# A change to a kernel

A Trainium2 kernel in raw Bass. Each change is traced through the code before it is run; then its result is given, and at the end why.

## The inputs

From the reference program:

~~~python
kernel_name = 'mk_xattn_seq_d2_seqx_r2_630cf9'
~~~

The reference program's inputs, by name, type and shape:

~~~text
x: float32 [32, 224, 512]
ctx_512: float32 [32, 750, 256]
L0_xattn_Wq: float32 [512, 512]
L0_xattn_bq: float32 [512]
L0_xattn_Wk: float32 [256, 512]
L0_xattn_bk: float32 [512]
L0_xattn_Wv: float32 [256, 512]
L0_xattn_bv: float32 [512]
L0_xattn_gamma: float32 [512]
L0_xattn_beta: float32 [512]
L1_xattn_Wq: float32 [512, 512]
L1_xattn_bq: float32 [512]
L1_xattn_Wk: float32 [256, 512]
L1_xattn_bk: float32 [512]
L1_xattn_Wv: float32 [256, 512]
L1_xattn_bv: float32 [512]
L1_xattn_gamma: float32 [512]
L1_xattn_beta: float32 [512]
~~~

## The kernel

This version passes the check below. Parts that the changes do not touch are left out, as marked.

~~~python
from contextlib import ExitStack
import concourse.bass as bass
from concourse import mybir
ALU = mybir.AluOpType
ACT = mybir.ActivationFunctionType
F32 = mybir.dt.float32
F32R = mybir.dt.float32r
LAYERS = 2
EPS = 1e-6
LOOP_TURNS = 2
LOOP_UNITS = 2 * LOOP_TURNS
R_HALF = 1
# ... lines 13 to 15 left out
def make_schedule(batches):
# ... lines 17 to 21 left out
    class Unit:
# ... lines 23 to 32 left out
        def first(self):
# ... lines 34 to 37 left out
        def n(self, d=0, m=1, add=0):
            if self.j is None:
                return m * count(self.u + d) + add
            return self.j * (LOOP_UNITS * m) + (m * (self.u + d) + add)
# ... lines 42 to 56 left out
def build_xattn(nc, x, ctx, weights, out):
    B, T, E = x.shape
    _, M, L = ctx.shape
    P = 128
    TP, TH = T // 2, 2
    MC = 6
    MP = M // MC
    EC, LC = E // P, L // P
    HALF = MC // 2
# ... lines 66 to 72 left out
    with ExitStack() as stack:
# ... lines 74 to 77 left out
        def sem(name):
            return stack.enter_context(nc.semaphore(name))
# ... lines 80 to 83 left out
        c_col = sb("c_col", [P, LAYERS, LC + 1])
# ... lines 85 to 90 left out
        bk_col = sb("bk_col", [P, LAYERS, EC])
        bq_sum = sb("bq_sum", [P, EC])
        bq_row = sb("bq_row", [P, E])
        bk_row = sb("bk_row", [P, E])
        ident = sb("ident", [P, P])
        ones = sb("ones", [P, 2])
# ... lines 97 to 100 left out
        raw = sb("raw", [P, 2, MC, L])
# ... lines 102 to 118 left out
        probs = sb("probs", [P, 4, MC, T])
        psum3 = sb("psum3", [P, HALF, T])
        psum_all = sb("psum_all", [P, T])
        oT_hi = sb("oT_hi", [P, LC, T], F32R)
        oT_lo = sb("oT_lo", [P, LC, T], F32R)
        y = sb("y", [P, 2, TH, E])
        z = sb("z", [P, LAYERS, TH, E])
        bn = sb("bn", [P, 2, TH, 6])
        mv = sb("mv", [P, 2, TH, 2])
        ve = sb("ve", [P, 2, TH])
        rstd = sb("rstd", [P, 2, TH])
        nmr = sb("nmr", [P, 2, TH])
        Wq_raw = [y[:, :, :, :].rearrange("p a h e -> p (a h) e"), Wq_next[:, :, :]]
        WqT = y_out[:, :, :, :].rearrange("p a h e -> p (a h) e")
        Wk_raw = [x1[:, 0, :, :], Wk_next[:, :, :]]
        Wv_raw = [x1[:, 1, :, :], Wv_next[:, :, :]]
        WkT = probs[:, 1, :, :].rearrange("p c t -> p (c t)")[:, 0:EC * (L + 1)].rearrange("p (f l) -> p f l", f=EC)
        score_bank = [bank("score_bank0"), bank("score_bank1")]
        t_bank = [bank("t_bank0"), bank("t_bank1")]
        oq_bank = [bank("oq_bank0"), bank("oq_bank1")]
        pv_bank = [bank("pv_bank0"), bank("pv_bank1")]
        r_psum = oq_bank[R_HALF][0:TP, T:T + TH]
# ... lines 141 to 143 left out
        k_loaded = [sem("k_loaded0"), sem("k_loaded1")]
        v_loaded = [sem("v_loaded0"), sem("v_loaded1")]
        b_loaded = [sem("b_loaded0"), sem("b_loaded1")]
        rows_loaded = [sem("rows_loaded0"), sem("rows_loaded1")]
        bv_loaded = sem("bv_loaded")
        wT_ready = sem("wT_ready")
# ... lines 150 to 162 stand in the diff
        x_loaded = [sem("x_loaded0"), sem("x_loaded1")]
        xb_loaded = sem("xb_loaded")
        cb_loaded = sem("cb_loaded")
        raw_loaded = [[sem("raw_loaded00"), sem("raw_loaded01")], [sem("raw_loaded10"), sem("raw_loaded11")]]
# ... lines 167 to 175 left out
        dot_done = sem("dot_done")
# ... lines 177 to 182 left out
        smax_done = sem("smax_done")
        exp_done = sem("exp_done")
        rsum_done = sem("rsum_done")
        probs_done = sem("probs_done")
        psum3_done = sem("psum3_done")
        psum1_done = sem("psum1_done")
        psum_done = sem("psum_done")
        o_ready = sem("o_ready")
# ... lines 191 to 212 left out
        def turns(eng, turn, first=FIRST):
# ... lines 214 to 234 left out
        def is_last(u):
            return u.j is None and u.u == LAST
# ... lines 237 to 240 left out
        fold_bank = [score_bank + pv_bank, [score_bank[1], score_bank[0]] + pv_bank]
# ... lines 242 to 244 left out
        a0, a1, a2, b0 = Unit(0), Unit(2), Unit(4), Unit(3)
# ... lines 246 to 252 left out
        def _(sp):
            def load_q(l):
                W = weights[l]
                Wq = W["Wq"].rearrange("(c p) f -> p c f", p=P)
                for half in range(2):
                    cols = slice(half * E // 2, (half + 1) * E // 2)
                    sp.dma_start(Wq_raw[l][:, :, cols], Wq[:, :, cols]).then_inc(q_loaded[l][half], 16)
            def load_k(l):
                W = weights[l]
                sp.dma_start(Wk_raw[l], W["Wk"].rearrange("(c p) f -> p c f", p=P)).then_inc(k_loaded[l], 16)
            def load_v(l):
                sp.dma_start(Wv_raw[l], weights[l]["Wv"].rearrange("(c p) e -> p c e", p=P)).then_inc(v_loaded[l], 16)
            def load_rows(l):
                W = weights[l]
                sp.dma_start(bv_row[:, l, :], W["bv"].partition_broadcast(P)).then_inc(rows_loaded[l], 16)
                sp.dma_start(gamma_row[:, l, :], W["gamma"].partition_broadcast(P)).then_inc(rows_loaded[l], 16)
                sp.dma_start(beta_row[:, l, :], W["beta"].partition_broadcast(P)).then_inc(rows_loaded[l], 16)
            def load_x(u):
# ... lines 271 to 275 left out
                sp.dma_start(x0[0:TP, u.slot], x[u.batch()].rearrange("(h p) e -> p h e", h=TH)).then_inc(x_loaded[u.slot], 16)
# ... lines 277 to 298 left out
            def load_ctx(u, l):
                if not u.real:
                    return
                if u.past(-4):
                    sp.wait_ge(o_ready, u.n(-1, 2, l - 1))
# ... lines 304 to 306 left out
                sp.dma_start(raw[0:MP, u.slot, :, cols], src[:, :, cols]).then_inc(raw_loaded[u.slot][l], 16)
# ... lines 308 to 320 left out
            def load_first_ctx():
                src = ctx[0].rearrange("(c p) l -> p c l", c=MC)
                for half in range(2):
                    of = slice(half * HALF, (half + 1) * HALF)
                    sp.dma_start(raw[0:MP, 0, of, :], src[:, of, :]).then_inc(raw_loaded[0][half], 16)
# ... lines 326 to 355 left out
        def _(pe):
            def transpose_weights(l, part):
                b = weight_bank[l][part]
                if part in (0, EC // 2):
                    pe.wait_ge(q_loaded[l][part // (EC // 2)], 16)
                elif part == EC:
                    pe.wait_ge(k_loaded[l], 16)
                if l == 0 and part >= EC:
                    pe.wait_ge(WqT_done, part - EC + 1)
                elif l and part == 0:
                    pe.wait_ge(w_done, 1)
                elif l and part < EC:
                    pe.wait_ge(smax_done, (0, 0, 4, 6)[part])
                elif l and part == EC:
                    pe.wait_ge(d_done, 1)
                if part < EC:
                    for e in range(EC):
                        ins = nc.tensor.transpose(b[:, e * P:(e + 1) * P], Wq_raw[l][:, e, part * P:(part + 1) * P], ident[:, :])
                else:
                    for f in range(2):
                        for c in range(LC):
                            at = f * L + c * P
                            ff = 2 * (part - EC) + f
                            ins = nc.tensor.transpose(b[:, at:at + P], Wk_raw[l][:, c, ff * P:(ff + 1) * P], ident[:, :])
                ins.then_inc(wT_ready, 1)
            def fold_weights(l, e):
                if e == 0:
                    pe.wait_ge(WqT_done, EC * (l + 1))
                    pe.wait_ge(WkT_done, 3 * (l + 1))
                    if l:
                        pe.wait_ge(bq_done, EC)
                if l and e >= 2:
                    pe.wait_ge(y_done, e - 1)
                b = fold_bank[l][e]
                for f in range(EC):
# ... lines 391 to 409 stand in the diff
                for e in range(EC):
                    ins = nc.tensor.transpose(b[:, e * P:(e + 1) * P], w_col[:, e:e + 1].to_broadcast([P, P]), ident[:, :])
                ins.then_inc(w_ready, 1)
            def transpose_first_x():
                pe.wait_ge(x_loaded[0], 16)
                for g in range(2):
                    for e in range(2):
                        for h in range(TH):
                            ee = 2 * g + e
                            ins = nc.tensor.transpose(first_x(g)[:, e, h * TP:(h + 1) * TP], x0[0:TP, 0, h, ee * P:(ee + 1) * P],
                                                      ident[0:TP, 0:TP])
                    ins.then_inc(x_turned, 1)
            def transpose_first_ctx(p):
# ... lines 423 to 426 left out
                for l in range(LC):
                    for c in range(2):
                        ins = nc.tensor.transpose(first_ctx(p)[:, l, c * MP:(c + 1) * MP], raw[0:MP, 0, 2 * p + c, l * P:(l + 1) * P],
                                                  ident[0:MP, 0:MP])
                ins.then_inc(ctx_turned, first_pieces[p])
            def transpose_x(u, g):
# ... lines 433 to 441 left out
                for e in range(2):
                    for h in range(TH):
                        at = e * T + h * TP
                        ee = 2 * g + e
                        ins = nc.tensor.transpose(b[:, at:at + TP], x_in(u, h)[:, ee * P:(ee + 1) * P],
                                                  ident[0:TP, 0:TP])
                ins.then_inc(xT_ready, 1)
            def spread_d(u):
                if not u.real:
                    return
                pe.wait_ge(dot_done, u.n(m=2))
# ... lines 453 to 459 left out
                for h in range(TH):
                    ins = nc.tensor.transpose(b[:, h * TP:(h + 1) * TP], d_col[0:TP, h:h + 1].to_broadcast([TP, P]),
                                              ident[0:TP, 0:TP])
                ins.then_inc(d_ready, 1)
            def q_product(u, l):
                if not u.real:
                    return
                if u.first and l == 0:
                    pe.wait_ge(A_lo_done, EC * (u.layer + 1))
                if u.first and u.layer == 0:
                    pe.wait_ge(ctxT_lo_done, PIECES_OF_PAIR[l])
                if u.past(-2):
                    pe.wait_ge(oT_lo_done, u.n(-2, 2, l - 1))
                    if l == R_HALF:
                        pe.wait_ge(resid_done, u.n(-2, 2))
                o = oq_bank[l][:, 0:T]
                for e in range(EC):
                    if l == 0 and e % 2 == 0:
                        pe.wait_ge(xT_hi_done, u.n(m=2, add=e // 2 - 1))
                    nc.tensor.matmul(o, A_hi[:, u.layer, e, l * P:(l + 1) * P], xT_hi[:, u.par, e, :], start=(e == 0), stop=False)
                    nc.tensor.matmul(o, A_lo[:, u.layer, e, l * P:(l + 1) * P], xT_hi[:, u.par, e, :], start=False, stop=False)
                for e in range(EC):
                    if l == 0 and e % 2 == 0:
                        pe.wait_ge(xT_lo_done, u.n(m=2, add=e // 2 - 1))
                    ins = nc.tensor.matmul(o, A_hi[:, u.layer, e, l * P:(l + 1) * P], xT_lo[:, u.par, e, :],
                                           start=False, stop=(e == EC - 1))
                ins.then_inc(q_ready, 1)
            def score_product(u, p):
# ... lines 488 to 492 left out
                if u.past(-1) or p == 2:
                    pe.wait_ge(smax_done, u.n(m=6, add=2 * p - 8))
                b = score_bank[(u.pair0() + p) % 2]
                for c in range(2):
# ... lines 497 to 503 left out
                    for l in range(LC):
                        if p == 0 and c == 0:
                            pe.wait_ge(qT_lo_done, u.n(m=2, add=l - 1))
                        ins = nc.tensor.matmul(o, cT_hi[:, u.slot, l, cols], qT_lo[:, l, :], start=False, stop=(l == LC - 1))
                ins.then_inc(s_ready, 1)
            def o_product(u, l):
                if not u.real or is_last(u):
                    return
                cols = slice(l * P, (l + 1) * P)
                if u.layer == 0:
                    pe.wait_ge(raw_loaded[u.slot][l], u.turns(16))
                if u.at(1).real:
                    pe.wait_ge(qT_lo_done, u.n(1, 2, l - 1))
                elif u.past(-1):
                    pe.wait_ge(resid_done, u.n(-1, 2))
                o = oq_bank[l][:, 0:T]
                for c in range(MC):
                    if l == 0 and c % HALF == 0:
                        pe.wait_ge(probs_done, u.n(m=2, add=c // HALF - 1))
                    ins = nc.tensor.matmul(o, raw[0:MP, u.slot, c, cols], probs[0:MP, u.par4, c, :],
                                           start=(c == 0), stop=(c == MC - 1))
                if l == R_HALF:
                    pe.wait_ge(psum_done, u.n())
                    for h in range(TH):
                        ins = nc.tensor.matmul(r_psum[:, h:h + 1], psum_all[0:MP, h * TP:(h + 1) * TP], ones[0:MP, 0:1],
                                               start=True, stop=True)
                ins.then_inc(o_ready, 1)
            def pv_product(u, h, at_end=False):
# ... lines 532 to 537 left out
                if u.first and u.layer == 0:
                    pe.wait_ge(bq_done, h + 1)
# ... lines 540 to 546 left out
                for l in range(LC):
                    if h == 0:
                        pe.wait_ge(oT_lo_done, u.n(m=2, add=l - 1))
                    ins = nc.tensor.matmul(o, oT_lo[:, l, rows], Wv_hi[:, u.layer, l, :], start=False, stop=(l == LC - 1))
                ins.then_inc(pv_ready, 1)
            def last_o_product(u):
                pe.wait_ge(resid_done, u.n(-1, 2))
                for c in range(MC):
                    pe.wait_ge(last_probs_done, c + 1)
                    for l in range(LC):
                        ins = nc.tensor.matmul(oq_bank[l][:, 0:T], raw[0:MP, u.slot, c, l * P:(l + 1) * P], probs[0:MP, u.par4, c, :],
                                               start=(c == 0), stop=(c == MC - 1))
                        if c == MC - 1:
                            ins.then_inc(o_ready, 1)
                pe.wait_ge(psum_done, u.n())
                for h in range(TH):
                    ins = nc.tensor.matmul(last_r[:, h:h + 1], psum_all[0:MP, h * TP:(h + 1) * TP], ones[0:MP, 0:1],
                                           start=True, stop=True)
                ins.then_inc(last_r_ready, 1)
            def opening():
                pe.wait_ge(consts_ready, 4)
                for part in range(6):
                    transpose_weights(0, part)
                fold_weights(0, 0)
                transpose_first_x()
# ... lines 572 to 579 stand in the diff
                q_product(a0, 1)
                score_product(a0, 0)
# ... lines 582 to 603 stand in the diff
                score_product(a1, 2)
                transpose_x(b0, 1)
                q_product(b0, 0)
                q_product(b0, 1)
                o_product(a1, 0)
# ... lines 609 to 611 left out
                o_product(a1, 1)
                score_product(b0, 2)
                q_product(a2, 0)
# ... lines 615 to 618 left out
                q_product(a2, 1)
                o_product(b0, 0)
            opening()
            def turn(i, j):
                a, b = units(i, j)
                score_product(a(+0), 0)
                o_product(b(-1), 1)
# ... lines 626 to 630 left out
                q_product(b(+0), 0)
# ... lines 632 to 637 left out
                o_product(a(+0), 1)
                score_product(b(+0), 2)
                q_product(a(+1), 0)
# ... lines 641 to 643 left out
                q_product(a(+1), 1)
                o_product(b(+0), 0)
# ... lines 646 to 650 left out
        def _(act):
            for l in range(LAYERS):
                W = weights[l]
                act.dma_start(bq_col[:, l, :], W["bq"].rearrange("(c p) -> p c", p=P),
                              allow_slow_non_contiguous=True).then_inc(b_loaded[l], 16)
                act.dma_start(bk_col[:, l, :], W["bk"].rearrange("(c p) -> p c", p=P),
                              allow_slow_non_contiguous=True).then_inc(b_loaded[l], 16)
            def load_rows(first):
                W = weights[0]
                if first == 0:
                    act.dma_start(bq_row[:, :], W["bq"].partition_broadcast(P)).then_inc(bqk_rows_loaded, 16)
                    act.dma_start(bk_row[:, :], W["bk"].partition_broadcast(P)).then_inc(bqk_rows_loaded, 16)
                elif first == 1:
                    act.dma_start(gamma_row[:, 0, :], W["gamma"].partition_broadcast(P)).then_inc(rows_loaded[0], 16)
# ... lines 665 to 670 stand in the diff
                act.wait_ge(b_loaded[l], 16 * 2)
                act.activation(WkT[:, :, L:L + 1], bk_col[:, l, :].unsqueeze(2), ACT.Identity).then_inc(WkT_done, 1)
                for g in range(2):
                    b = weight_bank[l][EC + g]
                    act.wait_ge(wT_ready, 6 * l + EC + g + 1)
                    act.activation(WkT[:, 2 * g:2 * g + 2, 0:L], b[:, :].rearrange("p (f l) -> p f l", f=2),
                                   ACT.Identity).then_inc(WkT_done, 1)
            def A_hi_part(l, e):
                act.wait_ge(A_ready, EC * l + e + 1)
                act.activation(A_hi[:, l, e, :], fold_bank[l][e][:, 0:L], ACT.Identity).then_inc(A_hi_done, 1)
            def Wv_hi_part(l):
                act.wait_ge(v_loaded[l], 16)
                act.activation(Wv_hi[:, l, :, :], Wv_raw[l], ACT.Identity).then_inc(Wv_hi_done, 1)
# ... lines 684 to 686 left out
            def ctxT_hi(u, g):
                if u.layer or not u.real:
                    return
                act.wait_ge(ctx_turned, u.batch(PIECES, g + 1))
                if u.j is not None or u.batch0 >= 2:
                    act.wait_ge(s_ready, u.n(-1, 3, PAIRS_OF_PIECE[g] - 3))
                cols = piece(g)
                act.activation(cT_hi[:, u.slot, :, cols], turned_ctx(g)[:, :, 0:cols.stop - cols.start],
                               ACT.Identity).then_inc(ctxT_hi_done, 1)
            def xT_hi_part(u, g):
                if not u.real:
                    return
                if u.layer:
                    act.wait_ge(xT_ready, u.batch(2, g + 1))
                    src = t_bank[0][:, 0:2 * T].rearrange("p (e t) -> p e t", e=2)
                else:
                    act.wait_ge(x_turned, u.batch(2, g + 1))
                    src = first_x(g) if u.first else turned_x(g)
# ... lines 705 to 707 left out
            def d_out(u):
# ... lines 709 to 711 left out
                if u.past(-1):
                    act.wait_ge(smax_done, u.n(-1, 6))
                act.activation(d_row[:, :], t_bank[0][:, 0:T], ACT.Identity).then_inc(d_done, 1)
            def q_hi(u, l):
                if not u.real:
                    return
                act.wait_ge(q_ready, u.n(m=2, add=l - 1))
# ... lines 719 to 725 stand in the diff
                if not u.real or is_last(u):
                    return
                act.wait_ge(smax_done, u.n(m=6, add=HALF * (half + 1) - 6))
                for c in range(HALF * half, HALF * (half + 1)):
                    ins = act.activation(probs[0:MP, u.par4, c, :], probs[0:MP, u.par4, c, :], ACT.Exp,
                                         bias=neg_max[0:MP, u.par4, c:c + 1], scale=-1.0, accum_out=ssum[0:MP, u.par4, c:c + 1])
                ins.then_inc(exp_done, 1)
            def last_exp(u, c):
                act.wait_ge(smax_done, u.n(m=6, add=c + 1 - 6))
                act.activation(probs[0:MP, u.par4, c, :], probs[0:MP, u.par4, c, :], ACT.Exp,
                               bias=neg_max[0:MP, u.par4, c:c + 1], scale=-1.0,
                               accum_out=ssum[0:MP, u.par4, c:c + 1]).then_inc(last_exp_done, 1)
            def normalise(u, half):
                if not u.real or is_last(u):
                    return
                act.wait_ge(rsum_done, u.n(m=2, add=half - 1))
                for c in range(HALF * half, HALF * (half + 1)):
                    ins = act.activation(probs[0:MP, u.par4, c, :], probs[0:MP, u.par4, c, :], ACT.Identity,
                                         scale=rsum[0:MP, u.par4, c:c + 1])
                ins.then_inc(probs_done, 1)
            def o_hi(u, l, at_end=False):
                if not u.real or is_last(u) != at_end:
                    return
                act.wait_ge(o_ready, u.n(m=2, add=l - 1))
                if u.past(-1) and l == 0:
                    act.wait_ge(pv_ready, u.n(-1, 2))
                act.activation(oT_hi[:, l, :], oq_bank[l][:, 0:T], ACT.Identity).then_inc(oT_hi_done, 1)
            def standardise(u, h, at_end=False):
# ... lines 754 to 756 left out
                if u.past(-2):
                    act.wait_ge(zg_done, u.n(-2, 2, h - 1))
                    if u.layer == 0:
                        act.wait_ge(xT_ready, u.batch(2))
                        act.wait_ge(dot_done, u.n(1, 2))
                act.activation(z[0:TP, u.layer, h, :], y[0:TP, u.par, h, :], ACT.Identity, bias=nmr[0:TP, u.par, h:h + 1],
                               scale=rstd[0:TP, u.par, h:h + 1]).then_inc(z_done, 1)
            def turn(i, j):
# ... lines 765 to 770 left out
                ctxT_hi(a(-1), 3)
# ... lines 772 to 778 left out
                normalise(a(-1), 0)
                normalise(a(-1), 1)
                q_hi(b(-1), 1)
                if j is None and i == 2:
                    Wv_hi_part(1)
# ... lines 784 to 790 left out
                ctxT_hi(a(+0), 0)
                q_hi(a(+0), 0)
                normalise(b(-1), 0)
                exps(b(-1), 1)
                normalise(b(-1), 1)
                q_hi(a(+0), 1)
# ... lines 797 to 837 stand in the diff
            standardise(unit_in_front, 0, True)
            standardise(unit_in_front, 1, True)
            o_hi(last_unit, 0, True)
            o_hi(last_unit, 1, True)
        @block.vector
        def _(dve):
            def WqT_out(l, part):
                if l and part == 0:
                    dve.wait_ge(w_ready, l)
                    dve.wait_ge(rows_loaded[0], 16 * 2)
                    dve.wait_ge(b_loaded[1], 16 * 2)
                dve.wait_ge(wT_ready, 6 * l + part + 1)
                b = weight_bank[l][part]
                if l:
                    dve.tensor_tensor(WqT[:, part, :], b[:, :], gamma_row[:, 0, :], ALU.mult).then_inc(WqT_done, 1)
                else:
                    dve.tensor_copy(WqT[:, part, :], b[:, :]).then_inc(WqT_done, 1)
            def sum_beta(part):
                if part:
                    dve.wait_ge(bq_done, part)
# ... lines 858 to 872 stand in the diff
                b = fold_bank[l][e]
# ... lines 874 to 882 stand in the diff
            def Wv_lo_part(l):
                dve.wait_ge(Wv_hi_done, l + 1)
                dve.tensor_tensor(Wv_lo[:, l, :, :], Wv_raw[l], Wv_hi[:, l, :, :].bitcast(F32), ALU.subtract).then_inc(Wv_lo_done, 1)
            def first_ctxT_lo(p):
# ... lines 887 to 901 left out
            def turn_ctx(u, g):
                if not u.real:
                    return
                if g == 0:
                    dve.wait_ge(cb_loaded, u.batch(CB_DMAS * 16))
                if g == 0:
                    dve.wait_ge(xT_lo_done, u.n(m=2))
                else:
                    dve.wait_ge(ctxT_lo_done, u.batch(PIECES, g))
                src = cb[:, :, :, :].rearrange("p l c s -> p l (c s)")[:, :, g * PC:(g + 1) * PC]
                dve.transpose(turned_ctx(g), src).then_inc(ctx_turned, 1)
# ... lines 913 to 919 left out
            def xT_lo_part(u, g):
# ... lines 921 to 923 left out
                src = t_bank[0][:, 0:2 * T].rearrange("p (e t) -> p e t", e=2) if u.layer else (first_x(g) if u.first else turned_x(g))
                dve.tensor_tensor(xT_lo[:, u.par, 2 * g:2 * g + 2, :], src,
                                  xT_hi[:, u.par, 2 * g:2 * g + 2, :].bitcast(F32), ALU.subtract).then_inc(xT_lo_done, 1)
            def dot(u, h):
                if not u.real:
                    return
# ... lines 930 to 936 stand in the diff
                        dve.wait_ge(z_done, u.n(-UNIT_GAP, 2))
                    if u.past(-1):
                        dve.wait_ge(d_ready, u.n(-1))
                if u.past(-1) or h:
                    dve.wait_ge(dot_done, u.n(m=2, add=h - 2))
                dve.tensor_tensor_reduce(dot_junk[0:TP, :], x_in(u, h), w_row[0:TP, u.layer, :], 1.0,
                                         c_col[0:TP, u.layer, LC:LC + 1], ALU.mult, ALU.add,
                                         d_col[0:TP, h:h + 1]).then_inc(dot_done, 1)
            def q_lo(u, l):
# ... lines 946 to 952 stand in the diff
                                         op0=ALU.add, op1=ALU.subtract).then_inc(qT_lo_done, 1)
            def score_max(u, c, at_end=False):
                if not u.real or is_last(u) != at_end:
                    return
                if c == 0:
                    dve.wait_ge(d_done, u.n())
                    if u.past(-4):
                        dve.wait_ge(o_ready, u.n(-4, 2))
                        dve.wait_ge(psum3_done, u.n(-4))
                if c % 2 == 0:
                    dve.wait_ge(s_ready, u.n(m=3, add=c // 2 - 2))
                    dve.sem_inc(wait_alone, 1)
                b = score_bank[(u.pair0() + c // 2) % 2]
                dve.tensor_tensor_reduce(probs[0:MP, u.par4, c, :], b[0:MP, (c % 2) * T:(c % 2 + 1) * T], d_row[0:MP, :], -SCALE,
                                         3.4e38, ALU.add, ALU.min, neg_max[0:MP, u.par4, c:c + 1]).then_inc(smax_done, 1)
            def last_normalise(u, c):
                dve.wait_ge(last_exp_done, c + 1)
                dve.reciprocal(rsum[0:MP, u.par4, c:c + 1], ssum[0:MP, u.par4, c:c + 1]).then_inc(last_rsum_done, 1)
                dve.wait_ge(last_rsum_done, c + 1)
                dve.tensor_scalar(probs[0:MP, u.par4, c, :], probs[0:MP, u.par4, c, :], rsum[0:MP, u.par4, c:c + 1], None,
                                  ALU.mult).then_inc(last_probs_done, 1)
            def invert_sum(u, half):
                if not u.real or is_last(u):
                    return
                cols = slice(HALF * half, HALF * (half + 1))
                dve.wait_ge(exp_done, u.n(m=2, add=half - 1))
                dve.reciprocal(rsum[0:MP, u.par4, cols], ssum[0:MP, u.par4, cols]).then_inc(rsum_done, 1)
            def o_lo(u, l, at_end=False):
                if not u.real or is_last(u) != at_end:
                    return
                dve.wait_ge(oT_hi_done, u.n(m=2, add=l - 1))
                dve.tensor_tensor(oT_lo[:, l, :], oq_bank[l][:, 0:T], oT_hi[:, l, :].bitcast(F32),
                                  ALU.subtract).then_inc(oT_lo_done, 1)
            def residual(u, h, at_end=False):
                if not u.real or is_last(u) != at_end:
# ... lines 988 to 1046 left out
            def turn(i, j):
# ... lines 1048 to 1089 left out
                invert_sum(a(+0), 0)
# ... lines 1091 to 1093 left out
                dot(b(+0), 0)
                add_pv(b(-1), 0)
                q_lo(b(+0), 0)
                invert_sum(a(+0), 1)
                dot(b(+0), 1)
# ... lines 1099 to 1111 left out
                turn_ctx(a(+1), 0)
            for part in range(EC):
                WqT_out(0, part)
            A_lo_part(0, 0)
            xT_lo_part(a0, 0)
# ... lines 1117 to 1145 stand in the diff
            residual(a0, 0)
            sum_beta(3)
            residual(a0, 1)
            add_pv(a0, 0)
# ... lines 1150 to 1155 left out
            A_lo_part(1, 0)
            turn_x(a1, 0)
            shift(a0, 0)
            shift(a0, 1)
            A_lo_part(1, 1)
            xT_lo_part(a1, 0)
# ... lines 1162 to 1180 stand in the diff
            ctxT_lo(a1, 3)
            xT_lo_part(b0, 0)
            score_max(a1, 2)
# ... lines 1184 to 1186 left out
            invert_sum(a1, 0)
            score_max(a1, 5)
            xT_lo_part(b0, 1)
            dot(b0, 0)
            q_lo(b0, 0)
            invert_sum(a1, 1)
            dot(b0, 1)
# ... lines 1194 to 1200 left out
            Wv_lo_part(1)
            turn_ctx(a2, 0)
# ... lines 1203 to 1235 left out
        def _(pool):
            pool.memset(ident[:, :], 0.0).then_inc(consts_ready, 1)
            pool.memset(ones[:, :], 1.0).then_inc(consts_ready, 1)
            pool.memset(minus_half[:, :], -0.5).then_inc(consts_ready, 1)
            pool.memset(cb[:, :, CFULL, :], 0.0).then_inc(cb_cleared, 1)
            pool.wait_ge(consts_ready, 3)
# ... lines 1242 to 1260 stand in the diff
                    pool.wait_ge(o_ready, u.n(-1, 2, R_HALF - 1))
                pool.tensor_tensor(psum_all[0:MP, :], psum3[0:MP, 0, :], psum3[0:MP, 2, :], ALU.add).then_inc(psum_done, 1)
            def last_sum_probs(u):
                for c in range(1, MC):
                    pool.wait_ge(last_probs_done, c + 1)
                    of = probs[0:MP, u.par4, 0, :] if c == 1 else psum3[0:MP, 0, :]
                    to = psum3[0:MP, 0, :]
# ... lines 1268 to 1270 left out
                    if c == MC - 1:
                        pool.wait_ge(o_ready, u.n(-1, 2, R_HALF - 1))
                        to, done = psum_all[0:MP, :], psum_done
                    pool.tensor_tensor(to, of, probs[0:MP, u.par4, c, :], ALU.add).then_inc(done, 1)
# ... lines 1275 to 1278 left out
            def inverse_deviation(u):
                if not u.real or is_last(u):
# ... lines 1281 to 1284 left out
            def scale(u, h, at_end=False):
                if not u.real or is_last(u) or is_in_front(u) != at_end:
                    return
                pool.wait_ge(z_done, u.n(m=2, add=h - 1))
                if u.first and h == 0:
# ... lines 1290 to 1297 left out
            def add_beta(u, h, at_end=False):
                if not u.real or is_last(u) or is_in_front(u) != at_end:
# ... lines 1300 to 1303 left out
            def turn(i, j):
# ... lines 1305 to 1315 left out
                sum_thirds(a(+0))
                sum_two(a(+0))
                add_beta(a(-1), 1)
                inverse_deviation(b(-1))
                sum_probs(a(+0))
                scale(b(-1), 0)
            turns(pool, turn)
            last_sum_probs(last_unit)
            for h in range(TH):
                scale(unit_in_front, h, True)
            for h in range(TH):
                add_beta(unit_in_front, h, True)
            for h in range(TH):
                last_inverse_deviation(last_unit, h)
_NAMES = ("Wq", "bq", "Wk", "bk", "Wv", "bv", "gamma", "beta")
def kernel(**inputs):
# ... lines 1332 to 1343 left out
    weights = [{n: given(f"L{l}_xattn_{n}") for n in _NAMES} for l in range(LAYERS)]
    out = nc.dram_tensor("out_0_dram", x.shape, _mybir.dt.float32, kind="ExternalOutput").ap()
    build_xattn(nc, x, ctx, weights, out)
    r = _run(nc, [arrays], core_ids=[0])
    return r.results[0]["out_0_dram"]
~~~

## The check

Each version is built for the chip and then run in the instruction-level simulator with its race detector on. The run must end, and the outputs must be finite and agree with the reference within bounds. A version can fail by a data race, a semaphore race, a deadlock, NaN or inf, wrong values, a read of memory that it has not written, or a refusal by the build. The simulator fills memory that was never written with NaN and refuses most reads of bytes that still belong to an earlier tile.

## Change 1, to the kernel above

~~~diff
--- before.py
+++ after.py
@@ -150,13 +150,16 @@
         WqT_done = sem("WqT_done")
         WkT_done = sem("WkT_done")
         bqk_rows_loaded = sem("bqk_rows_loaded")
+        bk_row_loaded = sem("bk_row_loaded")
+        bq_spread = sem("bq_spread")
+        bq_row_done = sem("bq_row_done")
+        first_psum_done = sem("first_psum_done")
         bq_done = sem("bq_done")
         A_ready = sem("A_ready")
         A_hi_done = sem("A_hi_done")
         A_lo_done = sem("A_lo_done")
         w_ready = sem("w_ready")
         w_done = sem("w_done")
-        c_ready = sem("c_ready")
         c_done = sem("c_done")
         Wv_hi_done = sem("Wv_hi_done")
         Wv_lo_done = sem("Wv_lo_done")
@@ -391,19 +394,26 @@
                     ins = nc.tensor.matmul(b[:, 0:L + 1], WqT[:, f, e * P:(e + 1) * P], WkT[:, f, :],
                                            start=(f == 0), stop=(f == EC - 1))
                 ins.then_inc(A_ready, 1)
-            def fold_c():
-                l = 1
-                pe.wait_ge(b_loaded[l], 16 * 2)
-                pe.wait_ge(A_lo_done, EC * l + 1)
-                b = fold_bank[l][0]
-                for c in range(LC):
-                    for f in range(EC):
-                        nc.tensor.matmul(b[:, c:c + 1], WkT[:, f, c * P:(c + 1) * P], bq_sum[:, f:f + 1],
-                                         start=(f == 0), stop=(f == EC - 1))
+            def spread_bq():
+                pe.wait_ge(bq_done, EC)
+                pe.wait_ge(smax_done, MC)
                 for f in range(EC):
-                    ins = nc.tensor.matmul(b[:, LC:LC + 1], bk_col[:, l, f:f + 1].to_broadcast([P, P]), bq_sum[:, f:f + 1],
-                                           start=(f == 0), stop=(f == EC - 1))
-                ins.then_inc(c_ready, 1)
+                    ins = nc.tensor.transpose(score_bank[1][:, f * P:(f + 1) * P], bq_sum[:, f:f + 1].to_broadcast([P, P]), ident[:, :])
+                ins.then_inc(bq_spread, 1)
+            def first_o_product():
+                for half in range(2):
+                    pe.wait_ge(probs_done, half + 1)
+                    for l in range(LC):
+                        for c in range(half * HALF, (half + 1) * HALF):
+                            ins = nc.tensor.matmul(oq_bank[l][:, 0:T], raw[0:MP, 0, c, l * P:(l + 1) * P], probs[0:MP, 0, c, :],
+                                                   start=(c == 0), stop=(c == MC - 1))
+                        if half and l == 0:
+                            ins.then_inc(o_ready, 1)
+                pe.wait_ge(psum_done, 1)
+                for h in range(TH):
+                    ins = nc.tensor.matmul(r_psum[:, h:h + 1], psum_all[0:MP, h * TP:(h + 1) * TP], ones[0:MP, 0:1],
+                                           start=True, stop=True)
+                ins.then_inc(o_ready, 1)
             def fold_w(l):
                 pe.wait_ge(A_lo_done, EC * (l + 1))
                 b = fold_bank[l][2]
@@ -572,8 +582,8 @@
                 fold_weights(0, 1)
                 fold_weights(0, 2)
                 transpose_first_ctx(0)
+                fold_weights(0, 3)
                 transpose_first_ctx(1)
-                fold_weights(0, 3)
                 transpose_first_ctx(2)
                 q_product(a0, 0)
                 fold_w(0)
@@ -582,22 +592,19 @@
                 spread_d(a0)
                 score_product(a0, 1)
                 score_product(a0, 2)
-                for part in range(EC):
+                for part in range(6):
                     transpose_weights(1, part)
-                o_product(a0, 0)
-                o_product(a0, 1)
-                transpose_weights(1, EC)
-                transpose_weights(1, EC + 1)
+                first_o_product()
                 pv_product(a0, 0)
                 pv_product(a0, 1)
                 for e in range(EC):
                     fold_weights(1, e)
-                fold_c()
+                q_product(a1, 0)
+                q_product(a1, 1)
                 fold_w(1)
-                q_product(a1, 0)
+                spread_bq()
                 spread_d(a1)
-                q_product(a1, 1)
-                pe.wait_ge(c_done, LC + 2)
+                pe.wait_ge(bq_row_done, 1)
                 score_product(a1, 0)
                 transpose_x(b0, 0)
                 score_product(a1, 1)
@@ -665,6 +672,8 @@
                     act.dma_start(beta_row[:, 0, :], W["beta"].partition_broadcast(P)).then_inc(rows_loaded[0], 16)
                 else:
                     act.dma_start(bv_row[:, 0, :], W["bv"].partition_broadcast(P)).then_inc(bv_loaded, 16)
+                    act.wait_ge(c_done, LC + 1)
+                    act.dma_start(bk_row[:, :], weights[1]["bk"].partition_broadcast(P)).then_inc(bk_row_loaded, 16)
             def WkT_out(l):
                 if l:
                     act.wait_ge(w_ready, l)
@@ -719,7 +728,7 @@
                 if u.past(-1) and l == 0:
                     act.wait_ge(s_ready, u.n(-1, 3))
                 if u.first:
-                    act.wait_ge(c_done, LC + 2 if u.layer else l + 1)
+                    act.wait_ge(c_done, (LC + 1) * u.layer + l + 1)
                 act.activation(qT_hi[:, l, :], oq_bank[l][:, 0:T], ACT.Identity,
                                bias=c_col[:, u.layer, l:l + 1]).then_inc(qT_hi_done, 1)
             def exps(u, half):
@@ -797,41 +806,41 @@
                 ctxT_hi(a(+0), 1)
                 o_hi(b(-1), 0)
             WkT_out(0)
-            load_rows(0)
             A_hi_part(0, 0)
             xT_hi_part(a0, 0)
             xT_hi_part(a0, 1)
             A_hi_part(0, 1)
-            load_rows(1)
+            load_rows(0)
             A_hi_part(0, 2)
             first_ctxT_hi(0)
+            A_hi_part(0, 3)
             first_ctxT_hi(1)
-            A_hi_part(0, 3)
             first_ctxT_hi(2)
+            load_rows(1)
             q_hi(a0, 0)
             q_hi(a0, 1)
-            load_rows(2)
+            Wv_hi_part(0)
             d_out(a0)
             exps(a0, 0)
+            normalise(a0, 0)
             exps(a0, 1)
-            normalise(a0, 0)
             normalise(a0, 1)
-            Wv_hi_part(0)
+            load_rows(2)
+            WkT_out(1)
             o_hi(a0, 0)
             o_hi(a0, 1)
-            WkT_out(1)
             A_hi_part(1, 0)
             xT_hi_part(a1, 0)
             A_hi_part(1, 1)
             xT_hi_part(a1, 1)
+            A_hi_part(1, 2)
             standardise(a0, 0)
             standardise(a0, 1)
-            A_hi_part(1, 2)
             A_hi_part(1, 3)
             ctxT_hi(a1, 0)
             q_hi(a1, 0)
+            ctxT_hi(a1, 1)
             q_hi(a1, 1)
-            ctxT_hi(a1, 1)
             turns(act, turn, 2)
             for c in range(MC):
                 last_exp(last_unit, c)
@@ -858,15 +867,21 @@
                 b = weight_bank[1][part]
                 dve.tensor_tensor_reduce(z[:, 1, 0, :], b[:, :], beta_row[:, 0, :], 1.0, bq_col[:, 1, part:part + 1],
                                          ALU.mult, ALU.add, bq_sum[:, part:part + 1]).then_inc(bq_done, 1)
-            def fold_c(c):
+            def fold_c(l, c):
                 if c == 0:
-                    dve.wait_ge(k_loaded[0], 16)
-                    dve.wait_ge(bqk_rows_loaded, 16 * 2)
-                else:
-                    dve.wait_ge(c_done, c)
-                of = Wk_raw[0][:, c, :] if c < LC else bk_row[:, :]
+                    dve.wait_ge(k_loaded[l], 16)
+                    if l:
+                        dve.wait_ge(bq_row_done, 1)
+                        dve.wait_ge(bk_row_loaded, 16)
+                    else:
+                        dve.wait_ge(bqk_rows_loaded, 16 * 2)
+                if c or l:
+                    dve.wait_ge(c_done, (LC + 1) * l + c)
+                if l:
+                    dve.wait_ge(dot_done, 2 * TH)
+                of = Wk_raw[l][:, c, :] if c < LC else bk_row[:, :]
                 dve.tensor_tensor_reduce(dot_junk[:, :], of, bq_row[:, :], 1.0, 0.0, ALU.mult, ALU.add,
-                                         c_col[:, 0, c:c + 1]).then_inc(c_done, 1)
+                                         c_col[:, l, c:c + 1]).then_inc(c_done, 1)
             def A_lo_part(l, e):
                 if l and e == 0:
                     dve.wait_ge(w_ready, l)
@@ -874,9 +889,10 @@
                 dve.wait_ge(A_hi_done, EC * l + e + 1)
                 dve.tensor_tensor(A_lo[:, l, e, :], b[:, 0:L], A_hi[:, l, e, :].bitcast(F32), ALU.subtract)
                 dve.tensor_copy(w_col[:, e:e + 1], b[:, L:L + 1]).then_inc(A_lo_done, 1)
-            def take_c():
-                dve.wait_ge(c_ready, 1)
-                dve.tensor_copy(c_col[:, 1, :], fold_bank[1][0][:, 0:LC + 1]).then_inc(c_done, 1)
+            def take_bq_row():
+                dve.wait_ge(bq_spread, 1)
+                dve.wait_ge(c_done, LC + 1)
+                dve.tensor_copy(bq_row[:, :], score_bank[1][:, 0:E]).then_inc(bq_row_done, 1)
             def take_w(l):
                 dve.wait_ge(w_ready, l + 1)
                 dve.tensor_copy(w_row[:, l, :], fold_bank[l][2][:, 0:E]).then_inc(w_done, 1)
@@ -930,7 +946,7 @@
                 if h == 0:
                     if u.first:
                         dve.wait_ge(w_done, u.layer + 1)
-                        dve.wait_ge(c_done, LC + 1 + u.layer)
+                        dve.wait_ge(c_done, (LC + 1) * (u.layer + 1))
                     if u.layer == 0:
                         dve.wait_ge(x_loaded[u.slot], u.turns(16))
                     else:
@@ -946,7 +962,7 @@
                 if not u.real:
                     return
                 if u.first:
-                    dve.wait_ge(c_done, LC + 2 if u.layer else l + 1)
+                    dve.wait_ge(c_done, (LC + 1) * u.layer + l + 1)
                 dve.wait_ge(qT_hi_done, u.n(m=2, add=l - 1))
                 dve.scalar_tensor_tensor(out=qT_lo[:, l, :], in0=oq_bank[l][:, 0:T],
                                          scalar=c_col[:, u.layer, l:l + 1], in1=qT_hi[:, l, :].bitcast(F32),
@@ -1117,29 +1133,29 @@
             xT_lo_part(a0, 1)
             A_lo_part(0, 1)
             A_lo_part(0, 2)
-            fold_c(0)
             first_ctxT_lo(0)
+            A_lo_part(0, 3)
             first_ctxT_lo(1)
-            A_lo_part(0, 3)
-            fold_c(1)
-            fold_c(2)
+            fold_c(0, 0)
             first_ctxT_lo(2)
+            fold_c(0, 1)
             q_lo(a0, 0)
+            fold_c(0, 2)
             take_w(0)
             dot(a0, 0)
             q_lo(a0, 1)
             dot(a0, 1)
+            Wv_lo_part(0)
             for c in range(MC):
                 score_max(a0, c)
+            invert_sum(a0, 0)
             WqT_out(1, 0)
-            invert_sum(a0, 0)
             WqT_out(1, 1)
+            WqT_out(1, 2)
             invert_sum(a0, 1)
-            WqT_out(1, 2)
             WqT_out(1, 3)
             sum_beta(0)
             sum_beta(1)
-            Wv_lo_part(0)
             o_lo(a0, 0)
             sum_beta(2)
             o_lo(a0, 1)
@@ -1162,19 +1178,22 @@
             turn_x(a1, 1)
             xT_lo_part(a1, 1)
             A_lo_part(1, 2)
+            dot(a1, 0)
+            turn_ctx(a1, 0)
             A_lo_part(1, 3)
-            turn_ctx(a1, 0)
-            take_c()
-            take_w(1)
-            dot(a1, 0)
             dot(a1, 1)
             ctxT_lo(a1, 0)
+            turn_ctx(a1, 1)
             q_lo(a1, 0)
-            turn_ctx(a1, 1)
             ctxT_lo(a1, 1)
             q_lo(a1, 1)
+            take_w(1)
+            take_bq_row()
             turn_ctx(a1, 2)
+            fold_c(1, 0)
             ctxT_lo(a1, 2)
+            fold_c(1, 1)
+            fold_c(1, 2)
             score_max(a1, 0)
             turn_ctx(a1, 3)
             score_max(a1, 1)
@@ -1242,19 +1261,31 @@
             pool.affine_select(out=ident[:, :], in_=ident[:, :], compare_op=ALU.not_equal, fill=1.0, base=0,
                                pattern=[[-1, P]], channel_multiplier=1).then_inc(consts_ready, 1)
             pool.wait_ge(consts_ready, 4)
+            def first_sum_probs():
+                halves = [(probs[0:MP, 0, 0, :], 1), (psum3[0:MP, 0, :], 2), (psum3[0:MP, 0, :], 3), (psum3[0:MP, 0, :], 4),
+                          (psum3[0:MP, 0, :], 5)]
+                for k, (of, c) in enumerate(halves):
+                    if c in (1, HALF):
+                        pool.wait_ge(probs_done, 1 + c // HALF)
+                    if k:
+                        pool.wait_ge(first_psum_done, k)
+                    if c == MC - 1:
+                        pool.tensor_tensor(psum_all[0:MP, :], of, probs[0:MP, 0, c, :], ALU.add).then_inc(psum_done, 1)
+                    else:
+                        pool.tensor_tensor(psum3[0:MP, 0, :], of, probs[0:MP, 0, c, :], ALU.add).then_inc(first_psum_done, 1)
             def sum_thirds(u):
-                if not u.real or is_last(u):
+                if not u.real or is_last(u) or u.first and u.layer == 0:
                     return
                 pool.wait_ge(probs_done, u.n(m=2))
                 pool.tensor_tensor(psum3[0:MP, :, :], probs[0:MP, u.par4, 0:HALF, :], probs[0:MP, u.par4, HALF:MC, :],
                                    ALU.add).then_inc(psum3_done, 1)
             def sum_two(u):
-                if not u.real or is_last(u):
+                if not u.real or is_last(u) or u.first and u.layer == 0:
                     return
                 pool.wait_ge(psum3_done, u.n())
                 pool.tensor_tensor(psum3[0:MP, 0, :], psum3[0:MP, 0, :], psum3[0:MP, 1, :], ALU.add).then_inc(psum1_done, 1)
             def sum_probs(u):
-                if not u.real or is_last(u):
+                if not u.real or is_last(u) or u.first and u.layer == 0:
                     return
                 pool.wait_ge(psum1_done, u.n())
                 if u.past(-1):
~~~

### Trace

1. The diff, in order.
 - Semaphores: `bk_row_loaded`, `bq_spread`, `bq_row_done` and `first_psum_done` are added; `c_ready` is removed.
 - PE: `fold_c` is removed. `spread_bq` (writes `score_bank[1]`) and `first_o_product` (writes `oq_bank[0]`, `oq_bank[1]`, `r_psum`; waits `probs_done`, `psum_done`) are added.
 - PE opening: `fold_weights(0, 3)` moves before `transpose_first_ctx(1)`. All six parts of layer 1's weights are transposed before `first_o_product()`, which replaces `o_product(a0, 0)` and `o_product(a0, 1)`. The tail order changes.
 - ACT: `load_rows(2)` gains a `bk_row` reload. The `c_done` threshold in `q_hi` changes, and the opening order changes.
 - DVE: `fold_c(l, c)` is generalised, `take_bq_row` replaces `take_c`, the thresholds in `dot` and `q_lo` change, and the opening order changes.
 - Pool: `first_sum_probs` is defined. `sum_thirds`, `sum_two` and `sum_probs` now return early for `u.first and u.layer == 0`.

2. The `c_done` counts. With `LC` = 2 (`L // P`; `oq_bank` of two banks agrees with two), layer 0 brings `c_done` to 3 through `fold_c(0, 0)`, `(0, 1)`, `(0, 2)`. `q_hi(a0, l)` waits for l + 1, that is 1 and 2; `dot(a0, 0)` waits for 3. On DVE, `q_lo(a0, 0)` (needs 1) stands after `fold_c(0, 1)`, and `dot(a0, 0)` stands after `fold_c(0, 2)`. For layer 1 the thresholds are 4 and 5 for `q_hi`. All are reachable in queue order. The added layer 1 waits `3 * l + c` are 3, 4, 5, which fit `fold_c(1, 0..2)`.

3. Can the reload of `bk_row` overtake its reader? `act.wait_ge(c_done, LC + 1)` stands before the DMA, and the third increment belongs to `fold_c(0, 2)`, the reader of `bk_row`. The reload is ordered. `bq_row` is overwritten by `take_bq_row`, which waits `c_done` 3 as well, so that write is ordered too.

4. ACT's and DVE's interleave around the first softmax. ACT: `exps(a0, 0)` waits `smax_done` 3, then `normalise(a0, 0)` waits `rsum_done` 1. DVE: six `score_max`, then `invert_sum(a0, 0)`, which waits `exp_done` 1. No circle: ACT's first `exps` needs only `score_max`. Then DVE runs `WqT_out(1, 0)`, which waits `w_ready` 1, `rows_loaded[0]` 32 and `b_loaded[1]` 32. `gamma_row` and `beta_row` come from `load_rows(1)`, which ACT issued before `q_hi(a0, 0)`. `invert_sum(a0, 1)` stands after `WqT_out(1, 2)`, which waits `wT_ready` 9; PE's part 2 waits `smax_done` 4, already met. So `probs_done` reaches 2.

5. PE parts 4 and 5 for layer 1 wait `k_loaded[1]` and `d_done` 1; `d_out(a0)` precedes `exps` on ACT. The definition of `weight_bank` is left out, so its bank use cannot be checked here. Waits can be met.

6. `first_o_product`, by hand. half 0: `pe.wait_ge(probs_done, 1)`; for l = 0, c = 0, 1, 2 into `oq_bank[0]` with start at c = 0; for l = 1 the same into `oq_bank[1]`. half 1: `probs_done` 2; c = 3, 4, 5 into bank 0, then `ins.then_inc(o_ready, 1)` (value 1), then bank 1. Each open group has its own bank, so no start flag clears the other group's bits; the Trainium skill's PSUM page says a `first_mm` clears only the bank it writes. Then `pe.wait_ge(psum_done, 1)` stands before the `r_psum` matmuls and before the second `o_ready` increment. Question: who brings `psum_done` to 1?

7. Writers of `psum_done` after the change: `first_sum_probs` at c = `MC - 1`, `sum_probs(u)`, and `last_sum_probs(u)`. Take them one at a time.
 - `sum_probs(a0)`: the new guard `u.first and u.layer == 0` returns at once. `sum_thirds(a0)` and `sum_two(a0)` return at once as well. The name `first` denotes the first unit of its layer, as `if u.first and u.layer == 0` in `q_product` uses it, with `first_x(g) if u.first else turned_x(g)`; a0 = `Unit(0)` is that unit.
 - `first_sum_probs`: the pool hunk contains its `def`, followed directly by `def sum_thirds(u):`. No added line anywhere in the diff calls `first_sum_probs()`. The pool hunk is the last hunk, and the printed tail `turns(pool, turn)`, `last_sum_probs(last_unit)` is unchanged. A left-out line is unchanged from the earlier version, where that name did not exist, so an unchanged line cannot be its call.
 - `last_sum_probs(last_unit)` runs after `turns`, for the last unit.
 So a0 contributes no increment.

8. Can a later unit's `sum_probs` supply the 1? `sum_probs(a1)` follows `sum_two(a1)` and `sum_thirds(a1)`, whose first wait is `probs_done` at `u.n(m=2)`, above a0's 2 increments. Those come from `normalise(a1, ...)`, which needs `s_ready` from `score_product(a1, ...)`. On PE that stands after `first_o_product()` in the same queue. PE is held at `pe.wait_ge(psum_done, 1)`, so it never gets there.

9. Follow the stop. PE waits for `psum_done` 1. ACT does `WkT_out(1)`, then `o_hi(a0, 0)` (needs `o_ready` 1, met), then `o_hi(a0, 1)`, which waits `o_ready` 2; that increment is behind PE's wait. DVE finishes `o_lo(a0, 0)` and `sum_beta(2)`, then `o_lo(a0, 1)` waits `oT_hi_done` 2 from ACT. Pool's remaining work for a0 (`inverse_deviation`, `scale`) depends on `standardise(a0, ...)` on ACT, behind `o_hi(a0, 1)`; its work for a1 depends on step 8. No engine can move.

10. A second fault of the same family: `psum3_done` and `psum1_done` also lose a0's increment. In the printed code `sum_two` waits `psum3_done >= u.n()`, and `psum_done` uses `u.n()` likewise; a0's value is 1 (PE waits literal 1 in its place), so a1 would want 2 with only its own 1 posted. `first_sum_probs` would not post to either semaphore, so even a call would leave this. It is met later than step 9.

11. Could anything fail before the stop? The new operands before it are `bk_row` by DMA into SBUF, matmuls from SBUF to PSUM, and reordered existing calls; all are legal for their engines. The move of `fold_weights(0, 3)` ahead of `transpose_first_ctx(1)` is mirrored on ACT (`A_hi_part(0, 3)` before `first_ctxT_hi(1)`) and on DVE. The waits inside `transpose_first_ctx` are left out, so its bank reuse stays unverified, but nothing printed shows a race there. `Wv_hi_part(0)` earlier still waits `v_loaded[0]`, and `Wv_lo_part(0)` waits `Wv_hi_done`.

12. Weighing: the missing `first_sum_probs()` call makes `psum_done` stay 0 while PE waits for 1, on every schedule; the count mismatch in step 10 would stop the kernel later anyway. No earlier race or refusal appears in the printed lines. The forecast is a hang in the opening, with PE at `pe.wait_ge(psum_done, 1)` and ACT, DVE and Pool stopped behind it.

Verdict before the run: it deadlocks (chance of passing: 3 in 100).

### Result

The version deadlocked.

~~~text
DeadlockException: Deadlock detected!
simulate(): machine quiescent with 17 timeline(s) still parked — deadlock:
  Core 0: DVE waits for ACT, ACT waits for PE, PE waits for PL, PL waits for DVE.
  The program has branches, so an instruction said to be still to come may never run.
  Core 0: DVE is stuck at I-5161 (TensorTensor, kernel.py:1000): oT_hi_done (Sem165) is 1 and must be >= 2. ACT I-3870 (Activation, kernel.py:761) would add 1, but ACT is stuck at it; 46 more instructions would add to it.
  Core 0: ACT is stuck at I-3870 (Activation, kernel.py:761): o_ready (Sem164) is 1 and must be >= 2. PE I-800 (Matmult, kernel.py:414) would add 1, but comes 1 instruction after I-799, where PE is stuck; 46 more instructions would add to it.
  Core 0: PE is stuck at I-799 (Matmult, kernel.py:414): psum_done (Sem163) is 0 and must be >= 1. PL I-7104 (TensorTensor, kernel.py:1293) would 
~~~

## Trying a fix

Steps 7 to 9 found this: PE waits at psum_done >= 1 with 0 posted, ACT lacks o_ready 2 and DVE oT_hi_done 2, because first_sum_probs() is never called. Step 10's missing psum3_done and psum1_done counts need mending too. The message is cut in PE's line, at Pool's I-7104.

~~~diff
--- before.py
+++ after.py
@@ -1274,4 +1274,7 @@
                     else:
                         pool.tensor_tensor(psum3[0:MP, 0, :], of, probs[0:MP, 0, c, :], ALU.add).then_inc(first_psum_done, 1)
+                pool.wait_ge(psum_done, 1)
+                pool.sem_inc(psum3_done, 1)
+                pool.sem_inc(psum1_done, 1)
             def sum_thirds(u):
                 if not u.real or is_last(u) or u.first and u.layer == 0:
@@ -1351,4 +1354,5 @@
                 sum_probs(a(+0))
                 scale(b(-1), 0)
+            first_sum_probs()
             turns(pool, turn)
             last_sum_probs(last_unit)
~~~

The call posts psum_done 1 once probs_done reaches 2, which frees PE. The two added increments restore the counts that u.n() expects for later units, and they follow a wait on the last add, so probs and psum3 are no longer being read. The main risks are a fault hidden behind the stop, in the reordered opening or the new bq_row path, and left-out Pool lines that count differently. Chance of passing: 80 in 100.

The patched version passed the check.

The run confirms that the call and the restored counts suffice; it was not made on a chip. The patch cures the fault and keeps the change. No run tested the two `sem_inc` lines alone. The added `pool.wait_ge(psum_done, 1)` keeps Pool from going on until the last add has ended. Lowering the waits on `psum3_done` and `psum1_done` to the counts now posted is another place to mend.

## Why change 1 failed

The deciding rule comes from the code: a wait that no reachable increment meets never ends. The Trainium skill's page on debugging hangs lists unsatisfiable semaphore waits as a cause of hangs, so a chip would hang too (not run).

Before the change, a0 went through `sum_thirds`, `sum_two` and `sum_probs` like every other unit that is real and not last, and each posted its own semaphore, so the counts from `u.n()` held.

The trace in hindsight. The forecast was right, by the real cause. Step 7 decided it: no line calls `first_sum_probs()`, and step 8 shows that no later unit can supply the 1.

Step 9 goes wrong in part of a side claim: "Pool's remaining work for a0 (`inverse_deviation`, `scale`) depends on `standardise(a0, ...)` on ACT". That holds for `scale`, which waits `z_done`, but for `inverse_deviation` the order is likely the reverse. The message has PL waiting for DVE, and `standardise` reads `rstd`, which by its name `inverse_deviation` likely supplies; those lines are left out.

Step 10's shortfall follows from the printed counts, but no run showed it alone; the patched version makes it up with two increments. Step 10 did not list `score_max`'s wait on `psum3_done` at `u.n(-4)`. Steps 5 and 11 left `weight_bank` and `transpose_first_ctx` open; the patched version's run shows no fault there, in the simulator only.

To carry over. When a change gives one unit a special path and guards it out of the general one, check that the new function is actually called on its engine, and recount every semaphore the skipped calls used to increment.
